# A change to a kernel

A Trainium2 kernel in raw Bass. Each change is traced through the code before it is run; then its result is given, and at the end why.

## The inputs

The reference program's inputs, by name, type and shape:

~~~text
x: float32 [128, 64, 1024]
itok_B_8_3872: int32 [128]
L0_cond_log_dt: float32 [64]
L0_cond_C: float32 [64, 64, 2]
L0_cond_log_A_real: float32 [64, 64]
L0_cond_A_imag: float32 [64, 64]
L0_cond_D: float32 [64]
L0_ffn_route_w: float32 [8, 1024]
L0_ffn_A: float32 [8, 16, 1024]
L0_ffn_Bw: float32 [8, 1024, 16]
~~~

## The kernel

This version passes the check below. Parts that the changes do not touch are left out, as marked.

~~~python
import concourse.bass as bass
import numpy as np
from concourse import mybir
from contextlib import ExitStack
F32 = mybir.dt.float32
F32R = mybir.dt.float32r
I32 = mybir.dt.int32
ALU = mybir.AluOpType
ACT = mybir.ActivationFunctionType
AX = mybir.AxisListType
P = 128
ROUND = 12582912.0
TURN = 6.283185
def conv_ffn_kernel(nc, x, lens, log_dt, Cw, log_A_real, A_imag, D, route_w, Aw, Bw, out):
    B, H, L = x.shape
    N = A_imag.shape[1]
    E, R, _ = Aw.shape
    ER = E * R
    NB = L // P
    NE = NB // 2
    Q = 2 * P
    NS = NE - 1
    NW = ER + E
    HALF = L // 2
# ... lines 25 to 27 left out
    with ctx:
        def sb(name, shape, dt=F32):
            return ctx.enter_context(nc.sbuf_tensor(name, shape, dt))
        def bank(name):
            return ctx.enter_context(nc.psum_tensor(name, [P, 512], F32))
        def sem(name):
            return ctx.enter_context(nc.semaphore(name))
# ... lines 35 to 54 left out
        V, VH, VL, RHO = range(4)
# ... lines 56 to 60 left out
        FIRST = 4
        RHO_PARTS = [(0, FIRST), (FIRST, H // 2 - FIRST), (H // 2, H // 2)]
        COARSE, FINE = range(2)
# ... lines 64 to 84 left out
        CA = sb("CA", [H, 2, N])
# ... lines 86 to 122 left out
        Y = sb("Y", [P, 2, NE, P])
# ... lines 124 to 131 left out
        kdram = nc.dram_tensor("kdram", [2, P + Q], F32, kind="Internal").ap()
# ... lines 133 to 139 left out
        def psK(h):
            return psX[h.n][0:2, 0:P] if h.n < 2 else psS[0:2, 384:384 + P]
# ... lines 142 to 192 left out
        k_turned = sem("k_turned")
        krow_done = sem("krow_done")
        bhi_done = sem("bhi_done")
        blo_done = sem("blo_done")
# ... lines 197 to 224 left out
            def __init__(self, n):
                self.n = n
                self.half = n // 2
                self.quarter = n // 4
                self.s2 = n % 2
                self.s4 = n % 4
                self.there = 0 <= n < H
        class Part:
            def __init__(self, k, start, stop):
                self.k = k
                self.start = start
                self.n = stop - start
                self.heads = slice(start, stop)
        EDGES = [0, FIRST] + list(range(G16, H + 1, G16))
        parts = [Part(k, EDGES[k], EDGES[k + 1]) for k in range(len(EDGES) - 1)]
        def part_at(h):
            for part in parts[2:]:
                if part.start == h.n:
                    return part
            return None
        def is_head(h, *numbers):
            return h.n in numbers
        def exponents(eng, start, n):
            heads = slice(start, start + n)
            eng.tensor_tensor(rho16[:, heads, :],
                              tab1[:, RHO, heads].rearrange("p (h a) -> p h a", a=1).to_broadcast([P, n, G16]),
                              grid16[:, :].rearrange("p (a g) -> p a g", a=1).to_broadcast([P, n, G16]),
                              ALU.mult).then_inc(rho_done, 1)
        def need(eng, s, count):
            if count > 0:
                eng.wait_ge(s, count)
        def run_steps(step):
            for i in range(H + 1):
                step(lambda d, i=i: Head(i + d))
        def col(t, h):
            return t[:, h.n:h.n + 1]
        def eo(t, j):
            return t[:, j, :]
        @block.sync
        def _(sp):
            sp.dma_start(logs[:, 0:N], log_A_real).then_inc(in_logs, 16)
            sp.dma_start(A_im[:, :], A_imag).then_inc(in_par, 16)
            sp.dma_start(C_nat[:, :, :], Cw).then_inc(in_par, 16)
            def head_rows(t, h):
                return bass.AP(t.tensor, h.n * L, [[H * L, P], [1, L]])
            def load_x(h):
                need(sp, added, (h.n - 3) * 2)
                sp.dma_start(xt[h.s4][:, :], head_rows(x, h)).then_inc(x_in[h.s4], 16)
            def write_kernel(h):
                need(sp, krow_done, h.n + 1)
                need(sp, t_in[h.s2], h.half * 16)
                sp.dma_start(bass.AP(kdram.tensor, h.s2 * (P + Q), [[P, 2], [1, P]]),
                             krow[h.s2][:, :]).then_inc(k_out[h.s2], 16)
            def skew_kernel(h):
                need(sp, thi_done, h.n - 1)
                need(sp, tlo_done, h.n - 1)
                need(sp, k_out[h.s2], h.half * 16 + 16)
                sp.dma_start(Traw[h.s2][:, :],
                             bass.AP(kdram.tensor, h.s2 * (P + Q), [[1, P], [1, Q]])
                             ).then_inc(t_in[h.s2], 16)
            def store_half(h, j):
                need(sp, added, h.n * 2 + j + 1)
                half = slice(j * 512, (j + 1) * 512)
                sp.dma_start(bass.AP(out.tensor, h.n * L + j * 512, [[H * L, P], [1, 512]]),
                             ost[h.s2][:, half]).then_inc(o_out[h.s2], 16)
            def step(head):
                if head(2).there:
                    load_x(head(2))
                    write_kernel(head(2))
                    skew_kernel(head(2))
            load_x(Head(0))
            sp.dma_start(A_nat[:, :], Aw.rearrange("e r d -> (e r) d")).then_inc(in_A, 16)
            sp.dma_start(route_nat[:, :], route_w).then_inc(in_rw, 16)
            sp.wait_ge(zero_row, 2)
            sp.dma_start(Dcol[P - 1:P, :], D.rearrange("(a h) -> a h", a=1)).then_inc(in_D, 16)
            for s in range(2):
                sp.dma_start(kdram[s:s + 1, Q:Q + P], zeros[:, :]).then_inc(pad_done, 16)
            with nc.allow_non_contiguous_dma(reason="expert rows of 16"):
                for e in range(E):
                    sp.dma_start(B_nat[:, :, e * R:(e + 1) * R],
                                 Bw[e].rearrange("(j p) r -> p j r", p=P)).then_inc(in_B, 16)
            sp.dma_start(lens_i[:, :], lens.partition_broadcast(P)).then_inc(in_len, 16)
            load_x(Head(1))
            sp.wait_ge(pad_done, 32)
            for n in range(2):
                write_kernel(Head(n))
                skew_kernel(Head(n))
            run_steps(step)
            for j in range(2):
                store_half(Head(H - 1), j)
            for s in range(2):
                sp.wait_ge(o_out[s], 16 * (H // 2 + s))
                sp.wait_ge(k_out[s], 16 * (H // 2))
                sp.wait_ge(t_in[s], 16 * (H // 2))
        @block.gpsimd
        def _(pool):
# ... lines 321 to 343 left out
            def over(t):
                return t.rearrange("h (a n) -> h a n", a=1).to_broadcast([H, 2, N])
# ... lines 346 to 358 left out
            def angle_steps(part):
                need(pool, turns_done, part.k * 4)
                need(pool, frac2_done, part.k * 2)
                for t, table in ((step_h, VH), (step_t, V), (step_l, VL)):
                    pool.tensor_tensor(t[:, 0:part.n, :],
                                       tab1[:, table, part.heads].rearrange("p (h a) -> p h a", a=1)
                                       .to_broadcast([P, part.n, G16]),
                                       grid16[:, :].rearrange("p (a g) -> p a g", a=1)
                                       .to_broadcast([P, part.n, G16]), ALU.mult).then_inc(steps_done, 1)
            def turn_parts(part):
                need(pool, whole_done, part.k + 1)
                need(pool, turns_done, part.k * 4 + 4)
                need(pool, frac2_done, part.k * 2)
                pool.tensor_tensor(frac1[:, :, 0:part.n, :], whole[:, :, 0:part.n, :],
                                   turns_h[:, :, 0:part.n, :], ALU.subtract).then_inc(frac1_done, 1)
            def weigh(part):
                need(pool, wave_done, part.k + 1)
                for table, half, size in ((coarse, 0, COARSE), (fine, 0, FINE), (fine, 1, FINE)):
                    pool.tensor_tensor(table[:, half, part.heads, :], wave[:, size, 0:part.n, :],
                                       mag[:, size, part.heads, :], ALU.mult).then_inc(weighed, 1)
            def g_table(h):
                need(pool, mirrored, 4 * sum(part.start <= h.n for part in parts))
                need(pool, grev_done, h.n)
                wide = [P, 2, G16, G16]
                pool.tensor_tensor(
                    both[:, :, :, :],
                    coarse[:, :, h.n, :].rearrange("p t (a b) -> p t a b", b=1).to_broadcast(wide),
                    fine[:, :, h.n, :].rearrange("p t (a b) -> p t a b", a=1).to_broadcast(wide),
                    ALU.mult).then_inc(both_done, 1)
                need(pool, both_done, h.n + 1)
                need(pool, b_mm, h.n - 1)
                need(pool, ghi_done, h.n - 1)
                need(pool, glo_done, h.n - 1)
                pool.tensor_tensor(Grev[h.s2][:, :], both[:, 0, :, :].rearrange("p a b -> p (a b)"),
                                   both[:, 1, :, :].rearrange("p a b -> p (a b)"), ALU.add).then_inc(grev_done, 1)
            def g_lo(h):
                need(pool, ghi_done, h.n + 1)
                need(pool, y_mm, (h.n - 3) * 2)
                pool.tensor_tensor(Glo[h.s4][:, :], Grev[h.s2][:, ::-1], Ghi[h.s4][:, :].bitcast(F32),
                                   ALU.subtract).then_inc(glo_done, 1)
            def t_lo(h):
                need(pool, thi_done, h.n + 1)
                need(pool, y_mm, (h.n - 1) * 2)
                pool.tensor_tensor(Tlo[h.s2][:, :, :].rearrange("p a b -> p (a b)"), Traw[h.s2][:, ::-1],
                                   Thi[h.s2][:, :, :].rearrange("p a b -> p (a b)").bitcast(F32),
                                   ALU.subtract).then_inc(tlo_done, 1)
            def x_lo(h):
                need(pool, xeven_done, h.n + 1)
                need(pool, y_mm, (h.n - 1) * 2)
                pool.tensor_tensor(Xlo[h.s2][:, 0, :], xeven[:, :], Xhi[h.s2][:, 0, :].bitcast(F32),
                                   ALU.subtract).then_inc(xlo_even, 1)
            def s_lo(h):
                need(pool, shi_done, h.n + 1)
                need(pool, y_mm, (h.n - 1) * 2)
                pool.tensor_tensor(Slo[h.s2][:, :], Sf[h.s2][:, :], Shi[h.s2][:, :].bitcast(F32),
                                   ALU.subtract).then_inc(slo_done, 1)
            def step(head):
                if head(0).there and not is_head(head(0), 0):
                    s_lo(head(0))
                if head(1).there:
                    x_lo(head(1))
                if head(3).there:
                    g_table(head(3))
                if head(1).there:
                    t_lo(head(1))
                if head(3).there:
                    g_lo(head(3))
                if part_at(head(11)):
                    angle_steps(part_at(head(11)))
                if part_at(head(8)):
                    turn_parts(part_at(head(8)))
                if part_at(head(5)):
                    weigh(part_at(head(5)))
            first = [Head(n) for n in range(4)]
            angle_steps(parts[0])
            exponents(pool, *RHO_PARTS[1])
            turn_parts(parts[0])
            pool.wait_ge(rden_set, 2)
            pool.tensor_tensor(CA[:, :, :], Craw[:, :, :], over(rden[:, :]), ALU.mult).then_inc(ca_set, 1)
            exponents(pool, *RHO_PARTS[2])
            angle_steps(parts[1])
            pool.wait_ge(mag_done, 2)
            weigh(parts[0])
            g_table(first[0])
            x_lo(first[0])
            g_table(first[1])
            g_lo(first[0])
            g_lo(first[1])
            turn_parts(parts[1])
            t_lo(first[0])
            g_table(first[2])
            pool.wait_ge(mag_done, 4)
            weigh(parts[1])
            s_lo(first[0])
            g_lo(first[2])
            run_steps(step)
        @block.scalar
        def _(act):
            with nc.allow_non_contiguous_dma(reason="64 numbers"):
                act.dma_start(logs[:, N:N + 1], log_dt.rearrange("(h a) -> h a", a=1)).then_inc(in_logs, 16)
            act.wait_ge(cols_set, 2)
            act.activation(warm[:, :], quarter[:, :], ACT.Sin)
            def turns(part):
                need(act, steps_done, part.k * 3 + 3)
                need(act, frac1_done, part.k)
                need(act, whole_done, part.k)
                for size, scale in ((COARSE, float(G16)), (FINE, 1.0)):
                    act.activation(turns_h[:, size, 0:part.n, :], step_h[:, 0:part.n, :], ACT.Identity,
                                   scale=scale, bias=quarter[:, :]).then_inc(turns_done, 1)
                    act.activation(turns_t[:, size, 0:part.n, :], step_t[:, 0:part.n, :], ACT.Identity,
                                   scale=scale, bias=quarter[:, :]).then_inc(turns_done, 1)
            def sines(part):
                need(act, frac_done, part.k + 1)
                need(act, weighed, part.k * 3)
                act.activation(wave[:, :, 0:part.n, :], fraction[:, :, 0:part.n, :], ACT.Sin,
                               scale=TURN).then_inc(wave_done, 1)
            def magnitudes(heads):
                act.activation(mag[:, COARSE, heads, :], rho16[:, heads, :], ACT.Exp,
                               scale=float(G16)).then_inc(mag_done, 1)
                act.activation(mag[:, FINE, heads, :], rho16[:, heads, :], ACT.Exp).then_inc(mag_done, 1)
            def mirror(part):
                need(act, weighed, part.k * 3 + 3)
                top, low = slice(0, N), slice(N, P)
                for table, to, half, fr, scale in ((coarse, low, 1, top, 1.0), (coarse, top, 1, low, -1.0),
                                                   (fine, low, 0, top, 1.0), (fine, top, 1, low, 1.0)):
                    act.activation(table[to, half, part.heads, :], table[fr, half if table is fine else 0, part.heads, :],
                                   ACT.Copy, scale=scale).then_inc(mirrored, 1)
            def g_hi(h):
                need(act, grev_done, h.n + 1)
                need(act, y_mm, (h.n - 3) * 2)
                act.activation(Ghi[h.s4][:, :], Grev[h.s2][:, ::-1], ACT.Copy).then_inc(ghi_done, 1)
            def m_matrix(h):
                need(act, b_mm, h.n - 1)
                for j, table in enumerate((M0, M1)):
                    act.activation(Mx[h.s2][:, j * N:(j + 1) * N], twin[:, j * N:(j + 1) * N], ACT.Copy,
                                   scale=col(tab2[:, table, :], h)).then_inc(mx_done, 1)
                act.activation(Mx[h.s2][:, P:P + 1], col(tab2[:, CK, :], h), ACT.Copy).then_inc(mx_done, 1)
            def b_hi(h):
                need(act, b_mm, h.n + 1)
                need(act, k_turned, h.n - 1)
                act.activation(kcol[h.s2][:, 0:1], psB[:, 0, P:P + 1], ACT.Copy).then_inc(kcol_done, 1)
                act.activation(kcol[h.s2][:, 1:2], psB[:, 1, P:P + 1], ACT.Identity,
                               bias=Dcol[:, h.n:h.n + 1]).then_inc(kcol_done, 1)
                need(act, s_mm, h.n - 1)
                act.activation(Bhi[h.s2][:, :, :], psB[:, :, 0:P], ACT.Copy).then_inc(bhi_done, 1)
            def k_row(h):
                need(act, k_turned, h.n + 1)
                need(act, k_out[h.s2], h.half * 16)
                act.activation(krow[h.s2][:, :], psK(h), ACT.Copy).then_inc(krow_done, 1)
            def t_hi(h):
                need(act, t_in[h.s2], h.half * 16 + 16)
                need(act, y_mm, (h.n - 1) * 2)
                act.activation(Thi[h.s2][:, :, :].rearrange("p a b -> p (a b)"), Traw[h.s2][:, ::-1],
                               ACT.Copy).then_inc(thi_done, 1)
            def x_hi(h, j):
                need(act, xt_done, h.n * 2 + j + 1)
                need(act, y_mm, (h.n - 1) * 2)
                act.activation(eo(Xhi[h.s2], j), psX[j][:, :], ACT.Copy).then_inc(xhi_done, 1)
            def x_even(h):
                need(act, xlo_even, h.n)
                act.activation(xeven[:, :], psX[0][:, :], ACT.Copy).then_inc(xeven_done, 1)
            def store(h):
                need(act, added, h.n * 2 + 2)
                act.dma_start(bass.AP(out.tensor, h.n * L, [[H * L, P], [1, L]]),
                              ost[h.s2][:, :]).then_inc(o_out[h.s2], 16)
            def first_state(h):
                need(act, s_mm, h.n + 1)
                need(act, shi_done, h.n - 1)
                need(act, slo_done, h.n - 1)
                act.activation(Sf[h.s2][:, 0:P], psS[:, 0:P], ACT.Copy).then_inc(s0_copied, 1)
            def s_hi(h):
                need(act, s_carried, h.n * 2 + 2)
                need(act, y_mm, (h.n - 1) * 2)
                act.activation(Shi[h.s2][:, :], Sf[h.s2][:, :], ACT.Copy).then_inc(shi_done, 1)
            def w_hi(h):
                need(act, wh_turned, h.n + 1)
                need(act, up_mm, (h.n - 1) * 2)
                act.activation(whi[h.s2][:, :], psWh, ACT.Copy).then_inc(whi_done, 1)
            def step(head):
                if head(0).there and not is_head(head(0), 0):
                    first_state(head(0))
                if part_at(head(10)):
                    turns(part_at(head(10)))
                if part_at(head(6)):
                    sines(part_at(head(6)))
                if part_at(head(4)):
                    mirror(part_at(head(4)))
                if head(3).there:
                    m_matrix(head(3))
                if head(-2).there:
                    store(head(-2))
                if head(1).there and not is_head(head(0), 0):
                    x_hi(head(1), 0)
                    x_hi(head(1), 1)
                if head(0).there and not is_head(head(0), 0):
                    s_hi(head(0))
                if head(1).there and not is_head(head(0), 0):
                    x_even(head(1))
                if head(2).there:
                    b_hi(head(2))
                if head(-1).there:
                    w_hi(head(-1))
                if head(2).there:
                    k_row(head(2))
                if head(1).there:
                    t_hi(head(1))
                if head(3).there:
                    g_hi(head(3))
            first = [Head(n) for n in range(4)]
            x_hi(first[0], 0)
            x_hi(first[0], 1)
            x_even(first[0])
            act.wait_ge(tabs_turned, 1)
            act.activation(tab1[:, :, :], psY[0][:, 0:4 * H].rearrange("p (t h) -> p t h", h=H),
                           ACT.Copy).then_inc(tab_done, 1)
            act.wait_ge(tab_done, 1)
            turns(parts[0])
            act.wait_ge(phases_done, 1)
            act.activation(sine[:, :, :], phase[:, :, :], ACT.Sin, scale=TURN).then_inc(sines_done, 1)
            act.activation(sine_half[:, :, :], phase[:, :, :], ACT.Sin, scale=TURN / 2).then_inc(sines_done, 1)
            sines(parts[0])
            act.wait_ge(rho_done, 1)
            magnitudes(parts[0].heads)
            mirror(parts[0])
            act.wait_ge(rho_done, 3)
            magnitudes(slice(FIRST, H))
            turns(parts[1])
            act.wait_ge(tabs_turned, 2)
            act.activation(tab2[:, :, :], psY[1][:, 0:5 * H].rearrange("p (t h) -> p t h", h=H),
                           ACT.Copy).then_inc(tab_done, 1)
            act.wait_ge(tab_done, 2)
            m_matrix(first[0])
            m_matrix(first[1])
            act.wait_ge(in_D, 16)
            b_hi(first[0])
            k_row(first[0])
            g_hi(first[0])
            b_hi(first[1])
            k_row(first[1])
            g_hi(first[1])
            sines(parts[1])
            for j in range(2):
                act.wait_ge(b_turned, j + 1)
                act.activation(Bw_hi[:, j * 512:(j + 1) * 512], psY[j][:, :],
                               ACT.Copy).then_inc(bhi_set, 1)
            t_hi(first[0])
            first_state(first[0])
            m_matrix(first[2])
            x_hi(first[1], 0)
            x_hi(first[1], 1)
            x_even(first[1])
            mirror(parts[1])
            s_hi(first[0])
            g_hi(first[2])
            run_steps(step)
        @block.vector
        def _(dve):
            count = [0]
            def link(ins, but=0):
                count[0] += 1
                ins.then_inc(v_set, 1)
                dve.wait_ge(v_set, count[0] - but)
            TS, TT, STT = dve.tensor_scalar, dve.tensor_tensor, dve.scalar_tensor_tensor
            LOG2E, LN2_HI, LN2_LO = 1.4426950408889634, 0.693359375, -2.12194440e-4
            TAYLOR = (1 / 720, 1 / 120, 1 / 24, 1 / 6, 0.5, 1.0)
            def horner(p, r, c):
                return STT(p, p, c, r, ALU.add, ALU.mult)
            v, k, r, p, t = (ex[:, j, 0:N + 1] for j in range(5))
            dve.memset(quarter[0:N, :], -0.25).then_inc(cols_set, 1)
            dve.memset(quarter[N:P, :], 0.0).then_inc(cols_set, 1)
            dve.wait_ge(in_logs, 32)
            link(TS(v, logs[:, :], 88.0, -87.0, ALU.min, ALU.max))
            link(TS(k, v, LOG2E, ROUND, ALU.mult, ALU.add))
            link(TS(k, k, ROUND, None, ALU.subtract))
            link(STT(r, k, -LN2_HI, v, ALU.mult, ALU.add))
            link(STT(r, k, -LN2_LO, r, ALU.mult, ALU.add))
            link(TS(p, r, 1.0 / 5040, None, ALU.mult))
            link(horner(p, r, TAYLOR[0]))
            link(horner(p, r, TAYLOR[1]), 1)
            link(TS(t.bitcast(I32), k, 127.0, None, ALU.add), 1)
            link(horner(p, r, TAYLOR[2]), 1)
            link(TS(t.bitcast(I32), t.bitcast(I32), 23, None, ALU.logical_shift_left), 1)
            for c in TAYLOR[3:]:
                link(horner(p, r, c))
            STT(exps[:, :], p, 1.0, t, ALU.add, ALU.mult).then_inc(exps_set, 1)
            dve.wait_ge(exps_set, 1)
            dve.wait_ge(in_par, 32)
            ar, dt, Ai = exps[:, 0:N], exps[:, N:N + 1], A_im[:, :]
            link(TS(rr[:, 0:N], ar, dt, -1.0, ALU.mult, ALU.mult), 1)
            link(TS(w[:, :], Ai, dt, None, ALU.mult))
            v, k, r, p, t = (ex[:, j, :] for j in range(5))
            inv = 1.0 / (2.0 * np.pi)
            c1 = float(np.round(inv * 2**14) / 2**14)
            c2 = float(np.round((inv - c1) * 2**27) / 2**27)
            c3 = float(inv - c1 - c2)
            V0, VH0, VL0, rho = (pack1[:, j, 0, :] for j in (V, VH, VL, RHO))
            w1, v1 = w12[:, :].bitcast(F32), v12[:, :].bitcast(F32)
            scales = (1.0, float(Q))
            link(TS(rr[:, N:2 * N], rr[:, 0:N], float(Q), None, ALU.mult), 1)
            link(TS(V0, w[:, :], inv, None, ALU.mult), 1)
            link(TS(v, rr[:, :], 88.0, -87.0, ALU.min, ALU.max), 1)
            link(dve.tensor_copy(w12[:, :], w[:, :]), 1)
            link(TS(k, v, LOG2E, ROUND, ALU.mult, ALU.add), 1)
            link(TT(w2[:, :], w[:, :], w1, ALU.subtract), 1)
            link(TS(k, k, ROUND, None, ALU.subtract), 1)
            link(TS(err[:, :], w1, c1, None, ALU.mult), 1)
            link(STT(r, k, -LN2_HI, v, ALU.mult, ALU.add), 1)
            link(dve.tensor_copy(v12[:, :], V0), 1)
            link(STT(r, k, -LN2_LO, r, ALU.mult, ALU.add), 1)
            link(TT(err[:, :], v1, err[:, :], ALU.subtract), 1)
            link(TS(p, r, 1.0 / 5040, None, ALU.mult), 1)
            link(STT(err[:, :], w1, -c2, err[:, :], ALU.mult, ALU.add), 1)
            link(horner(p, r, TAYLOR[0]), 1)
            link(STT(err[:, :], w2[:, :], -c1, err[:, :], ALU.mult, ALU.add), 1)
            link(horner(p, r, TAYLOR[1]), 1)
            link(STT(err[:, :], w2[:, :], -c2, err[:, :], ALU.mult, ALU.add), 1)
            link(horner(p, r, TAYLOR[2]), 1)
            link(STT(VL0, w1, -c3, err[:, :], ALU.mult, ALU.add), 1)
            link(dve.tensor_copy(VH0, v1), 1)
            link(dve.tensor_copy(rho, rr[:, 0:N]), 1)
            link(horner(p, r, TAYLOR[3]))
            dve.tensor_copy(pack1[:, :, 1, :], pack1[:, :, 0, :]).then_inc(pack1_done, 1)
            for j, e in enumerate(scales):
                link(TS(turns_of[:, j, :], V0, e, ROUND, ALU.mult, ALU.add), 1)
            link(horner(p, r, TAYLOR[4]), 1)
            link(TS(turns_of[:, :, :], turns_of[:, :, :], ROUND, None, ALU.subtract), 1)
            link(horner(p, r, TAYLOR[5]), 1)
            for j, e in enumerate(scales):
                link(STT(phase[:, j, :], VH0, e, turns_of[:, j, :], ALU.mult, ALU.subtract), 1)
            link(TS(t.bitcast(I32), k, 127.0, None, ALU.add), 1)
            for j, e in enumerate(scales):
                link(STT(phase[:, j, :], VL0, -e, phase[:, j, :], ALU.mult, ALU.add), 1)
            link(TS(t.bitcast(I32), t.bitcast(I32), 23, None, ALU.logical_shift_left), 1)
            TS(phase[:, :, :], phase[:, :, :], 0.5, -0.5, ALU.min, ALU.max).then_inc(phases_done, 1)
            dve.wait_ge(v_set, count[0])
            link(STT(er[:, :], p, 1.0, t, ALU.add, ALU.mult), 1)
# ... lines 695 to 702 left out
            def over(t):
                return t.rearrange("h (a n) -> h a n", a=1).to_broadcast([H, 2, N])
            def whole_turns(part):
                need(dve, turns_done, part.k * 4 + 4)
                need(dve, frac1_done, part.k)
                dve.tensor_scalar(whole[:, :, 0:part.n, :], turns_t[:, :, 0:part.n, :], ROUND, ROUND,
                                  ALU.add, ALU.subtract).then_inc(whole_done, 1)
            def fractions(part):
                need(dve, frac1_done, part.k + 1)
                need(dve, frac_done, part.k)
                for size, scale in ((COARSE, float(G16)), (FINE, 1.0)):
                    dve.scalar_tensor_tensor(frac2[:, size, 0:part.n, :], step_l[:, 0:part.n, :], scale,
                                             frac1[:, size, 0:part.n, :], ALU.mult, ALU.add).then_inc(frac2_done, 1)
            def clamp(part):
                need(dve, frac2_done, part.k * 2 + 2)
                need(dve, wave_done, part.k)
                dve.tensor_scalar(fraction[:, :, 0:part.n, :], frac2[:, :, 0:part.n, :], -0.5, 0.5,
                                  ALU.max, ALU.min).then_inc(frac_done, 1)
            def x_lo(h):
                need(dve, xhi_done, h.n * 2 + 2)
                need(dve, y_mm, (h.n - 1) * 2)
                dve.tensor_tensor(eo(Xlo[h.s2], 1), psX[1][:, :], eo(Xhi[h.s2], 1).bitcast(F32),
                                  ALU.subtract).then_inc(xlo_odd, 1)
            def largest(h):
                need(dve, z_mm, h.n + 1)
                need(dve, gate_done, h.n)
                dve.reduce_max(top[:, :], psZ[:, 0:E], axis=AX.X).then_inc(top_done, 1)
            def first_largest(h):
                need(dve, top_done, h.n + 1)
                dve.scalar_tensor_tensor(rank[:, :], psZ[:, 0:E], top[:, :], desc[:, :],
                                         ALU.is_equal, ALU.mult).then_inc(rank_done, 1)
            def first_best(h):
                need(dve, rank_done, h.n + 1)
                dve.reduce_max(best[:, :], rank[:, :], axis=AX.X).then_inc(best_done, 1)
            def gates(h):
                need(dve, best_done, h.n + 1)
                need(dve, wh_done, h.n)
                dve.tensor_scalar(gate[:, :], rank[:, :], best[:, :], top[:, :],
                                  ALU.is_equal, ALU.mult).then_inc(gate_done, 1)
            def gated(h):
                need(dve, gate_done, h.n + 1)
                need(dve, wh_turned, h.n)
                dve.tensor_tensor(wh[:, :].rearrange("p (e r) -> p e r", r=R),
                                  psZ[:, E:NW].rearrange("p (e r) -> p e r", r=R),
                                  gate[:, :].rearrange("p (e a) -> p e a", a=1)
                                  .to_broadcast([P, E, R]), ALU.mult).then_inc(wh_done, 1)
            def carry(h):
                need(dve, s0_copied, h.n + 1)
                for j in range(NS - 1):
                    need(dve, s_carried, h.n * 2 + j)
                    old, new = slice(j * P, (j + 1) * P), slice((j + 1) * P, (j + 2) * P)
                    for to, fr in ((slice(0, N), slice(N, P)), (slice(N, P), slice(0, N))):
                        dve.scalar_tensor_tensor(brought[to, :], Sf[h.s2][fr, old],
                                                 tab2[fr, BR, h.n:h.n + 1], psS[to, new],
                                                 ALU.mult, ALU.add).then_inc(brought_done, 1)
                    need(dve, brought_done, h.n * 4 + j * 2 + 2)
                    dve.scalar_tensor_tensor(Sf[h.s2][:, new], Sf[h.s2][:, old], col(tab2[:, LR, :], h),
                                             brought[:, :], ALU.mult, ALU.add).then_inc(s_carried, 1)
            def b_lo(h):
                need(dve, bhi_done, h.n + 1)
                need(dve, s_mm, h.n - 1)
                dve.tensor_tensor(Blo[h.s2][:, :, :], psB[:, :, 0:P], Bhi[h.s2][:, :, :].bitcast(F32),
                                  ALU.subtract).then_inc(blo_done, 1)
            def w_lo(h):
                need(dve, whi_done, h.n + 1)
                need(dve, up_mm, (h.n - 1) * 2)
                dve.tensor_tensor(wlo[h.s2][:, :], psWh, whi[h.s2][:, :].bitcast(F32),
                                  ALU.subtract).then_inc(wlo_done, 1)
            def cut(h, j):
                need(dve, y_mm, h.n * 2 + j + 1)
                need(dve, z_mm, h.n)
                dve.tensor_tensor(Y[:, j, :, :].rearrange("p a b -> p (a b)"), psY[j][:, :],
                                  mask[:, j, :, :].rearrange("p a b -> p (a b)"),
                                  ALU.mult).then_inc(y_masked, 1)
            def add(h, j):
                need(dve, up_mm, h.n * 2 + j + 1)
                need(dve, x_in[h.s4], h.quarter * 16 + 16)
                need(dve, o_out[h.s2], h.half * 16)
                half = slice(j * 512, (j + 1) * 512)
                dve.tensor_tensor(ost[h.s2][:, half], psO[j][:, :], xt[h.s4][:, half],
                                  ALU.add).then_inc(added, 1)
            def step(head):
                if head(0).there:
                    carry(head(0))
                if is_head(head(0), 0):
                    x_lo(head(1))
                if head(-1).there:
                    largest(head(-1))
                if head(-1).there:
                    first_largest(head(-1))
                if part_at(head(9)):
                    whole_turns(part_at(head(9)))
                if part_at(head(7)):
                    fractions(part_at(head(7)))
                    clamp(part_at(head(7)))
                if head(-1).there:
                    first_best(head(-1))
                    gates(head(-1))
                    gated(head(-1))
                if head(1).there and not is_head(head(0), 0):
                    x_lo(head(1))
                if head(2).there:
                    b_lo(head(2))
                if head(-1).there:
                    w_lo(head(-1))
                if head(0).there:
                    cut(head(0), 0)
                    cut(head(0), 1)
                if head(-1).there:
                    add(head(-1), 0)
                    add(head(-1), 1)
            first = [Head(n) for n in range(4)]
            whole_turns(parts[0])
            dve.wait_ge(v_set, count[0])
            dve.wait_ge(sines_done, 2)
            link(TT(Lm1[:, 1, :], e1, sine[:, 0, :], ALU.mult), 1)
            link(STT(cm1[:, :, :], sine_half[:, :, :], -2.0, sine_half[:, :, :], ALU.mult, ALU.mult), 1)
            link(TT(pack2[:, BR, 0, :], sine[:, 1, :], e256, ALU.mult), 1)
            link(TT(em1[:, :], e1, cm1[:, 0, :], ALU.mult), 1)
            link(STT(pack2[:, LR, 0, :], cm1[:, 1, :], 1.0, e256, ALU.add, ALU.mult), 1)
            link(STT(Lm1[:, 0, :], e1, -1.0, em1[:, :], ALU.add, ALU.add), 1)
            fractions(parts[0])
            clamp(parts[0])
            dve.wait_ge(ca_set, 1)
            link(TT(prod[:, 1, :, :], CA[:, :, :], over(Lm1[:, 1, :]), ALU.mult), 1)
            link(TS(Lre[:, :], Lm1[:, 0, :], 1.0, None, ALU.add), 1)
            link(TT(prod[:, 0, :, :], CA[:, :, :], over(Lm1[:, 0, :]), ALU.mult))
            link(TT(pack2[:, CK, 0, :], prod[:, 0, 0, :], prod[:, 1, 1, :], ALU.subtract), 1)
            link(TT(pack2[:, CK, 1, :], prod[:, 0, 1, :], prod[:, 1, 0, :], ALU.add))
            link(dve.tensor_copy(pack2[:, LR, 1, :], pack2[:, LR, 0, :]), 1)
            link(TS(pack2[:, BR, 1, :], pack2[:, BR, 0, :], -1.0, None, ALU.mult), 1)
            link(TT(prod[:, 0, :, :], pack2[:, CK, :, :], over(Lre[:, :]), ALU.mult), 1)
            link(TT(prod[:, 1, :, :], pack2[:, CK, :, :], over(Lm1[:, 1, :]), ALU.mult))
            link(TT(pack2[:, M0, 0, :], prod[:, 0, 0, :], prod[:, 1, 1, :], ALU.subtract), 1)
            link(TT(pack2[:, M1, 0, :], prod[:, 0, 1, :], prod[:, 1, 0, :], ALU.add))
            dve.tensor_copy(pack2[:, M0, 1, :], pack2[:, M1, 0, :]).then_inc(pack2_done, 1)
            TS(pack2[:, M1, 1, :], pack2[:, M0, 0, :], -1.0, None, ALU.mult).then_inc(pack2_done, 1)
            x_lo(first[0])
            whole_turns(parts[1])
            dve.wait_ge(w_turned, 1)
            dve.tensor_copy(Wt[:, 0:4, E:NW], psZ[:, :].rearrange("p (c w) -> p c w", w=P)).then_inc(w_done, 1)
            dve.tensor_copy(Wt[:, 4:8, E:NW], psO[1][:, :].rearrange("p (c w) -> p c w", w=P)).then_inc(w_done, 1)
            dve.tensor_copy(Wt[:, :, 0:E], psS[:, 0:NB * E].rearrange("p (c w) -> p c w", w=E)).then_inc(w_done, 1)
            b_lo(first[0])
            dve.wait_ge(in_len, 16)
            link(dve.tensor_copy(lens_f[:, :], lens_i[:, :]))
            for c in range(NB):
                TS(mask[:, c % 2, c // 2, :], lens_f[:, :], posn[:, c:c + 1], None,
                   ALU.is_gt).then_inc(mask_done, 1)
            b_lo(first[1])
            fractions(parts[1])
            clamp(parts[1])
            for j in range(2):
                dve.wait_ge(bhi_set, j + 1)
                TT(Bw_lo[:, j * 512:(j + 1) * 512], psY[j][:, :],
                   Bw_hi[:, j * 512:(j + 1) * 512].bitcast(F32), ALU.subtract).then_inc(blo_set, 1)
            dve.wait_ge(mask_done, NB)
            dve.wait_ge(tab_done, 2)
            run_steps(step)
        @block.tensor
        def _(pe):
            def three(dst, pairs, first, last):
                n = 3 * len(pairs)
                i = 0
                for (ah, al), (bh, bl) in pairs:
                    for a, b in ((ah, bh), (ah, bl), (al, bh)):
                        mm = pe.matmul(dst, a, b, start=first and i == 0, stop=last and i == n - 1,
                                       skip_group_check=True)
                        i += 1
                return mm
            def turn_x(h, j):
                need(pe, x_in[h.s4], h.quarter * 16 + 16)
                need(pe, *((xlo_odd, h.n) if j else (xeven_done, h.n)))
                if is_head(h, 1):
                    pe.wait_ge(krow_done, j + 1)
                for c in range(NE):
                    at = (2 * c + j) * P
                    last = pe.transpose(psX[j][:, c * P:(c + 1) * P], xt[h.s4][:, at:at + P], ident[:, :])
                last.then_inc(xt_done, 1)
            def project(h, j):
                need(pe, y_masked, h.n * 2 + j + 1)
                if j == 0:
                    need(pe, wlo_done, h.n)
                for c in range(NE):
                    last = pe.matmul(psZ[:, 0:NW], Y[:, j, c, :], Wt[:, 2 * c + j, :],
                                     start=(j == 0 and c == 0), stop=(j == 1 and c == NE - 1),
                                     skip_group_check=True)
                if j == 1:
                    last.then_inc(z_mm, 1)
            def bring(h):
                need(pe, xhi_done, h.n * 2 + 2)
                need(pe, xlo_even, h.n + 1)
                need(pe, xlo_odd, h.n + 1)
                need(pe, bhi_done, h.n + 1)
                need(pe, blo_done, h.n + 1)
                need(pe, s_carried, h.n * 2)
                need(pe, krow_done, min(h.n + 2, H))
                w = NS * P
                three(psS[:, 0:w],
                      [((Bhi[h.s2][:, j, :], Blo[h.s2][:, j, :]), (Xhi[h.s2][:, j, 0:w], Xlo[h.s2][:, j, 0:w]))
                       for j in range(2)], True, True).then_inc(s_mm, 1)
            def inputs(h):
                need(pe, added, (h.n - 3) * 2 - 1)
                need(pe, blo_done, h.n)
                need(pe, mx_done, h.n * 3 + 3)
                need(pe, grev_done, h.n + 1)
                for j in range(2):
                    last = pe.matmul(psB[:, j, :], Grev[h.s2][:, j * P:(j + 1) * P],
                                     Mx[h.s2][:, :], start=True, stop=True, skip_group_check=True)
                last.then_inc(b_mm, 1)
            def turn_k(h):
                need(pe, kcol_done, h.n * 2 + 2)
                need(pe, krow_done, h.n)
                if h.n < 2:
                    need(pe, *((xlo_odd, 1) if h.n else (xeven_done, 1)))
                need(pe, s_carried, (h.n - 1) * 2)
                pe.transpose(psK(h), kcol[h.s2][:, :], ident[:, :]).then_inc(k_turned, 1)
            def within(h, j, behind):
                need(pe, thi_done, h.n + 1)
                need(pe, tlo_done, h.n + 1)
                T = [(Thi[h.s2][:, j, :], Tlo[h.s2][:, j, :]) for j in range(2)]
                X = [(Xhi[h.s2][:, j, :], Xlo[h.s2][:, j, :]) for j in range(2)]
                if is_head(h, 0):
                    pe.wait_ge(blo_set, j + 1)
                need(pe, y_masked, h.n * 2 - 1 + j)
                three(psY[j][:, :], [(T[0], X[j])], True, False)
                if j:
                    if behind.there:
                        turn_wh(behind)
                    three(psY[j][:, :], [(T[1], X[0])], False, False)
            def from_states(h):
                need(pe, shi_done, h.n + 1)
                need(pe, slo_done, h.n + 1)
                need(pe, glo_done, h.n + 1)
                for j in range(2):
                    G = tuple(g[h.s4][:, j * P:(j + 1) * P] for g in (Ghi, Glo))
                    three(psY[j][:, P:512], [(G, (Shi[h.s2][:, :], Slo[h.s2][:, :]))],
                          False, True).then_inc(y_mm, 1)
            def turn_wh(h):
                need(pe, wh_done, h.n + 1)
                need(pe, wlo_done, h.n)
                pe.transpose(psWh, wh[:, :], ident[:, :]).then_inc(wh_turned, 1)
            def up(h, ahead):
                need(pe, whi_done, h.n + 1)
                need(pe, wlo_done, h.n + 1)
                if ahead.there:
                    need(pe, blo_done, ahead.n + 1)
                for j in range(2):
                    need(pe, added, h.n * 2 - 1 + j)
                    half = slice(j * 512, (j + 1) * 512)
                    three(psO[j][:, :], [((whi[h.s2][:, :], wlo[h.s2][:, :]),
                                          (Bw_hi[:, half], Bw_lo[:, half]))],
                          True, True).then_inc(up_mm, 1)
            def step(head):
                if head(0).there:
                    bring(head(0))
                if head(-1).there:
                    project(head(-1), 0)
                    project(head(-1), 1)
                if head(1).there:
                    turn_x(head(1), 0)
                    turn_x(head(1), 1)
                if head(2).there and not is_head(head(0), 0):
                    inputs(head(2))
                if head(0).there:
                    within(head(0), 0, None)
                    within(head(0), 1, head(-1))
                if is_head(head(0), 0):
                    inputs(head(2))
                if head(2).there:
                    turn_k(head(2))
                if is_head(head(0), H):
                    turn_wh(head(-1))
                if head(0).there:
                    from_states(head(0))
                if head(-1).there:
                    up(head(-1), head(2))
            def turn_tables(pack, bank_, n):
                for t in range(n):
                    last = pe.transpose(bank_[:, t * H:(t + 1) * H],
                                        pack[:, t, :, :].rearrange("h a n -> h (a n)"), ident[0:H, 0:H])
                last.then_inc(tabs_turned, 1)
            first = [Head(n) for n in range(2)]
            pe.wait_ge(consts, 9)
            turn_x(first[0], 0)
            turn_x(first[0], 1)
            pe.wait_ge(pack1_done, 1)
            turn_tables(pack1, psY[0], 4)
            pe.wait_ge(in_A, 16)
            pe.wait_ge(in_rw, 16)
            for c in range(NB):
                cols = slice((c % 4) * P, (c % 4 + 1) * P)
                pe.transpose((psO[1] if c // 4 else psZ)[:, cols], A_nat[:, c * P:(c + 1) * P], ident[:, :])
            for c in range(NB):
                last = pe.transpose(psS[:, c * E:(c + 1) * E], route_nat[:, c * P:(c + 1) * P],
                                    ident[0:E, 0:E])
            last.then_inc(w_turned, 1)
            pe.wait_ge(pack2_done, 2)
            turn_tables(pack2, psY[1], 5)
            inputs(first[0])
            turn_k(first[0])
            pe.wait_ge(in_B, 16 * E)
            for c in range(NB):
                cols = slice((c % 4) * P, (c % 4 + 1) * P)
                if c % 4 == 0:
                    pe.wait_ge(tab_done, c // 4 + 1)
                last = pe.transpose(psY[c // 4][:, cols], B_nat[:, c, :], ident[:, :])
                if c % 4 == 3:
                    last.then_inc(b_turned, 1)
            inputs(first[1])
            turn_k(first[1])
            pe.wait_ge(w_done, 3)
            run_steps(step)
_INS = ['x', 'itok_B_8_3872', 'L0_cond_log_dt', 'L0_cond_C', 'L0_cond_log_A_real', 'L0_cond_A_imag',
        'L0_cond_D', 'L0_ffn_route_w', 'L0_ffn_A', 'L0_ffn_Bw']
def kernel(**inputs):
    import numpy as _np
    import concourse.bacc as _bacc
    from concourse import mybir as _mybir
    from concourse.bass_utils import run_bass_kernel_spmd as _run
    nc = _bacc.Bacc("TRN2", target_bir_lowering=False, num_devices=1)
    arrays, args = {}, []
    for name in _INS:
        a = _np.ascontiguousarray(inputs[name])
        arrays[f"in_{name}_dram"] = a
        args.append(nc.dram_tensor(f"in_{name}_dram", a.shape, _mybir.dt.from_np(a.dtype), kind="ExternalInput").ap())
    shape = inputs['x'].shape
    args.append(nc.dram_tensor("out_0_dram", shape, _mybir.dt.float32, kind="ExternalOutput").ap())
    conv_ffn_kernel(nc, *args)
    r = _run(nc, [arrays], core_ids=[0])
    return r.results[0]["out_0_dram"]
~~~

## The check

Each version is built for the chip and then run in the instruction-level simulator with its race detector on. The run must end, and the outputs must be finite and agree with the reference within bounds. A version can fail by a data race, a semaphore race, a deadlock, NaN or inf, wrong values, a read of memory that it has not written, or a refusal by the build. The simulator fills memory that was never written with NaN and refuses most reads of bytes that still belong to an earlier tile. The race detector takes semaphore waits and drains, with what follows from them, as order. Queue order serves between TensorE's matmuls and transposes, except in the row-tile case below; on another engine it does not order a compute instruction's write after an earlier compute instruction's read, whatever the distance. It also counts as data races, when nothing orders them, two engines on one PSUM bank and 32-partition quadrant, reads included; two matmuls from different row tiles of one tiling mode into one bank and quadrant; and two Pool instructions in which different Q7 cores both read or both write the same 16 partitions, the cores being counted from each operand's start partition. A wait on an engine's compute instruction covers its earlier compute instructions. Most reads of SBUF or PSUM bytes last written under another tensor's name are refused, padding included.

## Change 1, to the kernel above

~~~diff
--- before.py
+++ after.py
@@ -447,10 +447,10 @@
             turn_parts(parts[1])
             t_lo(first[0])
             g_table(first[2])
+            s_lo(first[0])
+            g_lo(first[2])
             pool.wait_ge(mag_done, 4)
             weigh(parts[1])
-            s_lo(first[0])
-            g_lo(first[2])
             run_steps(step)
         @block.scalar
         def _(act):
@@ -596,20 +596,20 @@
             b_hi(first[1])
             k_row(first[1])
             g_hi(first[1])
-            sines(parts[1])
             for j in range(2):
                 act.wait_ge(b_turned, j + 1)
                 act.activation(Bw_hi[:, j * 512:(j + 1) * 512], psY[j][:, :],
                                ACT.Copy).then_inc(bhi_set, 1)
             t_hi(first[0])
             first_state(first[0])
+            sines(parts[1])
             m_matrix(first[2])
             x_hi(first[1], 0)
             x_hi(first[1], 1)
             x_even(first[1])
-            mirror(parts[1])
             s_hi(first[0])
             g_hi(first[2])
+            mirror(parts[1])
             run_steps(step)
         @block.vector
         def _(dve):
@@ -838,24 +838,24 @@
             dve.tensor_copy(pack2[:, M0, 1, :], pack2[:, M1, 0, :]).then_inc(pack2_done, 1)
             TS(pack2[:, M1, 1, :], pack2[:, M0, 0, :], -1.0, None, ALU.mult).then_inc(pack2_done, 1)
             x_lo(first[0])
-            whole_turns(parts[1])
             dve.wait_ge(w_turned, 1)
             dve.tensor_copy(Wt[:, 0:4, E:NW], psZ[:, :].rearrange("p (c w) -> p c w", w=P)).then_inc(w_done, 1)
             dve.tensor_copy(Wt[:, 4:8, E:NW], psO[1][:, :].rearrange("p (c w) -> p c w", w=P)).then_inc(w_done, 1)
             dve.tensor_copy(Wt[:, :, 0:E], psS[:, 0:NB * E].rearrange("p (c w) -> p c w", w=E)).then_inc(w_done, 1)
-            b_lo(first[0])
+            whole_turns(parts[1])
             dve.wait_ge(in_len, 16)
             link(dve.tensor_copy(lens_f[:, :], lens_i[:, :]))
+            b_lo(first[0])
+            fractions(parts[1])
+            clamp(parts[1])
             for c in range(NB):
                 TS(mask[:, c % 2, c // 2, :], lens_f[:, :], posn[:, c:c + 1], None,
                    ALU.is_gt).then_inc(mask_done, 1)
-            b_lo(first[1])
-            fractions(parts[1])
-            clamp(parts[1])
             for j in range(2):
                 dve.wait_ge(bhi_set, j + 1)
                 TT(Bw_lo[:, j * 512:(j + 1) * 512], psY[j][:, :],
                    Bw_hi[:, j * 512:(j + 1) * 512].bitcast(F32), ALU.subtract).then_inc(blo_set, 1)
+            b_lo(first[1])
             dve.wait_ge(mask_done, NB)
             dve.wait_ge(tab_done, 2)
             run_steps(step)
@@ -956,6 +956,9 @@
             def step(head):
                 if head(0).there:
                     bring(head(0))
+                if is_head(head(0), 0):
+                    inputs(head(1))
+                    turn_k(head(1))
                 if head(-1).there:
                     project(head(-1), 0)
                     project(head(-1), 1)
@@ -1009,8 +1012,6 @@
                 last = pe.transpose(psY[c // 4][:, cols], B_nat[:, c, :], ident[:, :])
                 if c % 4 == 3:
                     last.then_inc(b_turned, 1)
-            inputs(first[1])
-            turn_k(first[1])
             pe.wait_ge(w_done, 3)
             run_steps(step)
 _INS = ['x', 'itok_B_8_3872', 'L0_cond_log_dt', 'L0_cond_C', 'L0_cond_log_A_real', 'L0_cond_A_imag',
~~~

### Trace

1. The hunks in order.
   - Pool prologue: `s_lo(first[0])` and `g_lo(first[2])` move ahead of `weigh(parts[1])` (Slo, Glo, coarse/fine; slo_done, glo_done, weighed).
   - ACT prologue: `sines(parts[1])` moves behind `first_state(first[0])`, and `mirror(parts[1])` behind `g_hi(first[2])` (wave, coarse, fine; wave_done, mirrored).
   - DVE prologue: `whole_turns(parts[1])`, `b_lo(first[0])`, `fractions`/`clamp` of parts[1] and `b_lo(first[1])` move around the Wt copies, masks and Bw_lo (whole_done, frac2_done, frac_done, blo_done, blo_set).
   - PE step: in step 0, after `bring(head(0))`, `inputs(head(1))` and `turn_k(head(1))` are added (psB, psX[1]; b_mm, k_turned).
   - PE prologue: `inputs(first[1])` and `turn_k(first[1])` are removed.

2. Pool. Does the new order close a loop with ACT? `s_lo(0)` needs shi_done 1, from ACT `s_hi(0)`. `g_lo(2)` needs ghi_done 3, from ACT `g_hi(2)`. ACT reaches both before `mirror(parts[1])`, which needs weighed 6. On the way ACT runs `sines(parts[1])`: frac_done 2 and weighed 3, where weighed 3 comes from `weigh(parts[0])`, earlier on Pool. `g_hi(2)` needs grev_done 3 from `g_table(first[2])`, also earlier. That table needs mirrored `4 * sum(part.start <= 2)` = 4 and b_mm 1. No loop between these two queues.

3. DVE. `whole_turns(parts[1])` needs turns_done 8 and frac1_done 1; ACT gives `turns(parts[1])` before `m_matrix(first[0])`. `turn_parts(parts[1])` on Pool then needs whole_done 2, and `fractions(parts[1])` needs frac1_done 2. Pool reaches that turn_parts after `g_lo(first[1])`, which needs ghi_done 2, which ACT gives in `g_hi(first[1])`, behind `b_hi(first[1])` and `k_row(first[1])`. So DVE's `fractions` depends on ACT passing head 1's B stage. The old order had that dependency too, with head 1's PE work in the prologue.

4. PE, with the numbers. The prologue now issues `inputs(first[0])` (b_mm 1), `turn_k(first[0])` (k_turned 1), the eight B transposes, then `pe.wait_ge(w_done, 3)`. DVE supplies all three Wt copies without anything of head 1. Step 0 then begins with `bring(head(0))`.

5. What does `bring` ask at h.n = 0? xhi_done 2, xlo_even 1, xlo_odd 1, bhi_done 1, blo_done 1, s_carried 0 (skipped), and `need(pe, krow_done, min(h.n + 2, H))`. H exceeds FIRST = 4, since RHO_PARTS takes H // 2 - FIRST heads, so the value is 2.

6. Who brings krow_done to 2? The printed increment is in ACT's `k_row`, one per head, so the second is `k_row(first[1])`. It starts with `need(act, k_turned, h.n + 1)` = 2. The printed increment of k_turned is `turn_k` on PE, one per head. Head 0's has run; head 1's now stands behind `bring(head(0))` in PE's own stream.

7. Could ACT reach `k_row(first[1])` otherwise? It stands earlier still, at `b_hi(first[1])`: `need(act, b_mm, h.n + 1)` = 2. b_mm is 1, and its second increment is the last matmul of `inputs(head(1))`, also behind bring. PE's reordering does not help: the Trainium skill's TensorE page has only LDWEIGHTS pulled ahead of in-flight matmuls, with MATMULs in program order. The unmet wait on krow_done precedes head 1's instructions in the stream. The cycle is PE bring(0) -> krow_done 2 -> ACT k_row(1) -> k_turned 2 -> PE turn_k(1) -> behind bring(0).

8. Do the others stop too? ACT waits at b_mm 2, so bhi_set never rises. Pool waits at `g_lo(first[1])` for ghi_done 2. DVE passes the Wt copies, `whole_turns(parts[1])` and `b_lo(first[0])`, then waits for frac1_done 2 in `fractions(parts[1])`. SP's `write_kernel(Head(1))` waits for krow_done 2. Nothing outside the cycle supplies the missing counts.

9. Is there a race before the stop? The moved `b_lo(first[0])` still reads psB behind bhi_done 1, and no second PE write to psB is issued. `whole_turns(parts[1])` rewrites whole behind frac1_done 1. The Wt copies keep w_turned 1. Those accesses are ordered.

10. Forecast: the cycle of steps 6 and 7 is met on every schedule, before the first step's matmuls. No ordering fault was found ahead of it, so the run should stop with all engines waiting.

Verdict before the run: it deadlocks (chance of passing: 2 in 100).

### Result

The version deadlocked.

~~~text
DeadlockException: Deadlock detected!
simulate(): machine quiescent with 27 timeline(s) still parked — deadlock:
  core 0 I-2075: parked on SemWait { wait: SyncWait { sync_type: semaphore, id: 155, ant_name: Some("b_mm"), wait_mode: sem_ge_imm, wait_value: Some(2), wait_reg: None }, receive_overhead_ns: 8 }
  core 0 I-4760: parked on SemWait { wait: SyncWait { sync_type: semaphore, id: 144, ant_name: Some("frac1_done"), wait_mode: sem_ge_imm, wait_value: Some(2), wait_reg: None }, receive_overhead_ns: 11 }
  core 0 I-718: parked on SemWait { wait: SyncWait { sync_type: semaphore, id: 152, ant_name: Some("ghi_done"), wait_mode: sem_ge_imm, wait_value: Some(2), wait_reg: None }, receive_overhead_ns: 35 }
[cut]
~~~

## Trying a fix

Steps 5 to 7 found it: b_mm 2 is ACT's wait in b_hi for head 1; ghi_done 2 and frac1_done 2 are step 8's followers. The message is cut. bring(0) needs no krow_done 2: psK puts heads 0 and 1 in psX, so exempting head 0 keeps the move.

~~~diff
--- before.py
+++ after.py
@@ -897,5 +897,6 @@
                 need(pe, blo_done, h.n + 1)
                 need(pe, s_carried, h.n * 2)
-                need(pe, krow_done, min(h.n + 2, H))
+                if not is_head(h, 0):
+                    need(pe, krow_done, min(h.n + 2, H))
                 w = NS * P
                 three(psS[:, 0:w],
~~~

bring(0) can issue, and inputs(1) and turn_k(1) follow with blo_done 1 and xlo_odd 1 available. psS stays guarded: w_done 3 precedes bring(0), and bring(1) waits for krow_done 3. turn_x(1) keeps its waits for krow rows in psX. The main risk is another loop in the moved prologues; following b_lo(1), sines(parts[1]), s_lo(0) and mirror(parts[1]) found none. Chance of passing: 90 in 100.

The patched version passed the check.

The pass confirms that the cycle is gone and that neither the dropped wait nor the moved prologues race or lock in the simulator; the patched version was not run on a chip. The patch cures the fault and keeps every line of the change. It gives up only head 0's wait on krow_done, which guarded no data in psS; no other printed place needs mending. No run tested the hunks apart.

## Why change 1 failed

The rule comes from the code: an engine cannot pass a wait whose count depends on its own later instructions. Before the change `inputs(first[1])` and `turn_k(first[1])` stood in the TensorE prologue, ahead of `run_steps(step)`, so the same wait in `bring` could be met. A chip would hang too, by the code's semaphores; not run.

The trace in hindsight. The forecast of a deadlock was right, and steps 5 to 7 decided it. Step 8 named in advance the three waits that the message prints. TensorE's own wait on krow_done is not among the printed lines; that it closed the cycle is borne out by the pass once head 0 no longer waits for it. Step 2 finds no loop between Pool and ACT, and the passing run, which keeps their new order, bears that out. Step 9's orderings were tested by the deadlocked run only up to the stop; the patched version keeps these moves, and no race was reported. Step 5 takes H to exceed 4 from the printed RHO_PARTS, which is an inference.

To carry over. When work moves from a prologue into a loop step behind another call on the same engine, follow every semaphore count that call waits for at its first trip, and check that none needs an increment that comes, directly or through another engine, from the work just moved.
